# A change to a kernel

A Trainium2 kernel in raw Bass. Each change is traced through the code before it is run; then its result is given, and at the end why.

## The inputs

From the reference program:

~~~python
kernel_name = 'mk_dlrm_tower_d1_rec_r8_e5a876'
~~~

The reference program's inputs, by name, type and shape:

~~~text
dense_ctx: float32 [512, 16]
ids: int32 [512, 40]
tbl_0: float32 [1000, 16]
tbl_1: float32 [12500, 16]
tbl_2: float32 [125000, 16]
tbl_3: float32 [125000, 16]
tbl_4: float32 [1250, 16]
tbl_5: float32 [125000, 16]
tbl_6: float32 [12500, 16]
tbl_7: float32 [1000, 16]
tbl_8: float32 [125000, 16]
tbl_9: float32 [12500, 16]
tbl_10: float32 [1000, 16]
tbl_11: float32 [12500, 16]
tbl_12: float32 [125000, 16]
tbl_13: float32 [12500, 16]
tbl_14: float32 [1000, 16]
tbl_15: float32 [1250, 16]
tbl_16: float32 [1250, 16]
tbl_17: float32 [1250, 16]
tbl_18: float32 [125000, 16]
tbl_19: float32 [1250, 16]
tbl_20: float32 [12500, 16]
tbl_21: float32 [1000, 16]
tbl_22: float32 [12500, 16]
tbl_23: float32 [12500, 16]
tbl_24: float32 [1250, 16]
tbl_25: float32 [125000, 16]
tbl_26: float32 [12500, 16]
tbl_27: float32 [125000, 16]
tbl_28: float32 [12500, 16]
tbl_29: float32 [125000, 16]
tbl_30: float32 [1000, 16]
tbl_31: float32 [1000, 16]
tbl_32: float32 [1250, 16]
tbl_33: float32 [1250, 16]
tbl_34: float32 [1000, 16]
tbl_35: float32 [125000, 16]
tbl_36: float32 [125000, 16]
tbl_37: float32 [1250, 16]
tbl_38: float32 [1250, 16]
tbl_39: float32 [125000, 16]
W_top1: float32 [400, 512]
b_top1: float32 [512]
W_top2: float32 [512, 256]
b_top2: float32 [256]
W_top3: float32 [256, 1]
L0_rec_k0: float32 [128, 40, 40]
L0_rec_k1: float32 [128, 128, 40]
L0_rec_k2: float32 [128, 128, 40]
~~~

## The kernel

This version passes the check below. Parts that the changes do not touch are left out, as marked.

~~~python
from contextlib import ExitStack
import concourse.bass as bass
from concourse import mybir
B, M, D, H = 512, 40, 16, 128
P = 128
BT = B // P
DG = 4
GROUPS = D // DG
COLS = DG * P
SH = 3
LOW = 64
ROWS = SH * M
NPAIR = (M // 2 + 1) // SH
MB = COLS // H
NB = M // MB
NE = NB // 2
KB = P // D
NK = D
GW = KB * M + KB
F1, F2 = 512, 256
ND = 16
O1, O2 = F1 // P, F2 // P
MACS = NE * MB
# ... lines 24 to 26 left out
ALU = mybir.AluOpType
ACT = mybir.ActivationFunctionType
AX = mybir.AxisListType
def build(nc, ids, tables, dense_t, k0a, k0b, k1, k2, w1, w1d, b1, w2, b2, w3, ident_in, mask_in, select_in, out):
    with ExitStack() as ctx:
        def sb(name, shape, dt=F32):
            return ctx.enter_context(nc.sbuf_tensor(name, shape, dt))
        def sem(name):
            return ctx.enter_context(nc.semaphore(name))
# ... lines 36 to 38 left out
        k1_hi = sb("k1_hi", [H, M * H], F32R)
        k1_lo = sb("k1_lo", [H, M * H], F32R)
# ... lines 41 to 44 left out
        b1_sb = sb("b1_sb", [P, O1])
        b2_sb = sb("b2_sb", [P, O2])
        ident = sb("ident", [P, P])
        mask = sb("mask", [P, KB])
        idx = sb("idx", [P, M], I32)
        emb_raw = sb("emb_raw", [P, M * D])
# ... lines 51 to 64 left out
        scaled = sb("scaled", [P, 2, NE * COLS])
        sums = sb("sums", [P, 2, 2 * MB, H])
# ... lines 67 to 70 left out
        scratch = nc.dram_tensor("x2_scratch", [P, D * H], F32, kind="Internal").ap()
        h1_sb = x2_g[:, 0:F1].rearrange("p (o b) -> p o b", o=O1)
        h2_sb = x2_g[:, F1:F1 + F2].rearrange("p (o b) -> p o b", o=O2)
# ... lines 74 to 82 left out
        ps = [ctx.enter_context(nc.psum_tensor(n, [P, COLS], F32))
              for n in ("ps_yd0", "ps_yd1", "ps_ya0", "ps_ya1", "ps_s0", "ps_s1", "ps_x1", "ps_tail")]
        ps_yd, ps_ya, ps_s, ps_x1, ps_tail = ps[0:2], ps[2:4], ps[4:6], ps[6], ps[7]
        idx_in = sem("idx_in")
# ... lines 87 to 89 left out
        gathered = sem("gathered")
# ... lines 91 to 97 left out
        emb_ready = sem("emb_ready")
        scal_ready = sem("scal_ready")
# ... lines 100 to 112 left out
        yd_full = sem("yd_full")
        ya_full = sem("ya_full")
        mac_done = sem("mac_done")
        scaled_ready = sem("scaled_ready")
        pool_added = sem("pool_added")
        x2_ready = sem("x2_ready")
# ... lines 119 to 125 left out
        z0_ready = sem("z0_ready")
# ... lines 127 to 130 left out
        h1_full = sem("h1_full")
        h1_ready = sem("h1_ready")
        h2_full = sem("h2_full")
        h2_ready = sem("h2_ready")
# ... lines 135 to 142 left out
        def scalar_of(m, d):
            return emb_sc[:, m * D + d:m * D + d + 1]
# ... lines 145 to 147 left out
        def _(sp):
            sp.dma_start(idx[:], ids[0:P, :]).then_inc(idx_in, 16)
            for dst, src in ((ident, ident_in), (mask, mask_in)):
                sp.dma_start(dst[:], src).then_inc(small_in, 16)
            for dst, src in ((pairs, k0a), (pairs_b, k0b), (select_stage, select_in)):
                sp.dma_start(dst, src).then_inc(small_in, 16)
            sp.dma_start(k1_stage, k1).then_inc(k1_in, 16)
            for dst, src in ((k2_sb, k2), (w1_sb, w1), (w2_sb, w2), (w3_sb, w3),
                             (b1_sb, b1), (b2_sb, b2)):
                sp.dma_start(dst[:], src).then_inc(late_in, 16)
            sp.dma_start(w1d_sb, w1d).then_inc(late_in, 16)
            def store_x2(bt, dq):
                g = bt * GROUPS + dq
                sp.wait_ge(x2_ready, (g + 1) * DG)
                sp.nop(nofuse=True)
                if dq == 0:
                    sp.wait_ge(x2g_in, bt * 16)
                    sp.nop(nofuse=True)
                sl = slice(dq * DG * H, (dq + 1) * DG * H)
# ... lines 167 to 192 left out
            def iteration(bt, tail):
                if tail:
                    store_x2(bt - 1, GROUPS - 1)
                    load_x2_g(bt - 1)
                store_x2(bt, 0)
                store_x2(bt, 1)
                lay_blocks(bt)
                store_x2(bt, 2)
                if tail:
                    store_y(bt - 1)
# ... lines 203 to 209 left out
        def _(pe):
            def x0_columns(L, t, dq):
                if dq == 0:
                    pe.wait_ge(emb_ready, t + 1)
                pe.wait_ge(prod_ready, L * NPAIR)
                pe.nop(nofuse=True)
                for i in range(DG):
                    ins = pe.transpose(ps_s[0][0:M, i * P:(i + 1) * P], emb_v[:, :, dq * DG + i], ident[:])
                ins.then_inc(x0_full, 1)
            def first_fields(L):
                pe.wait_ge(x0l_ready, L + 1)
                pe.matmul(ps_s[0][0:ROWS, :], select[:, 0:ROWS], x0_split[:],
                          start=True, stop=True).then_inc(rep_full, 1)
            def second_fields(L, t):
                if t == 1:
                    pe.wait_ge(rep_ready, L + 1)
                elif t > 1:
                    pe.wait_ge(prod_ready, L * NPAIR + t - 1)
                pe.matmul(ps_s[(t + 1) % 2][0:ROWS, :], select[:, (t + 1) * ROWS:(t + 2) * ROWS], x0_split[:],
                          start=True, stop=True).then_inc(shift_full, 1)
            def pair_matmul(L, t):
                if t == 0:
                    pe.wait_ge(x1_ready, L)
                pe.wait_ge(prodl_ready, L * NPAIR + t + 1)
                ks = slice(t * H, (t + 1) * H)
                pe.matmul(ps_x1[:], pairs_hi[:, ks], prod_hi[:, t % 2, :], start=(t == 0), stop=False)
                pe.matmul(ps_x1[:], pairs_lo[:, ks], prod_hi[:, t % 2, :], start=False, stop=False)
                pe.matmul(ps_x1[:], pairs_hi[:, ks], prod_lo[:, t % 2, :],
                          start=False, stop=(t == NPAIR - 1)).then_inc(pair_mm, 1)
            def bank(g, j, n):
                q = NB * j + n
                e = q // 2
                side, full, read = ((ps_yd, yd_full, mac_done), (ps_ya, ya_full, scaled_ready))[q % 2]
                if n == 0:
                    pe.wait_ge(x1l_ready, g * DG + j + 1)
                if not (isinstance(g, int) and g == 0 and e < 2):
                    done = g * (DG * NE) + e - 1
                    pe.wait_ge(read, done * MB if q % 2 == 0 else done)
                y = side[e % 2]
                hi, lo = x1_hi[:, j * P:(j + 1) * P], x1_lo[:, j * P:(j + 1) * P]
                ks = slice(n * COLS, (n + 1) * COLS)
                pe.matmul(y[:], hi, k1_hi[:, ks], start=True, stop=False)
                pe.matmul(y[:], hi, k1_lo[:, ks], start=False, stop=False)
                ins = pe.matmul(y[:], lo, k1_hi[:, ks], start=False, stop=True)
                ins.then_inc(full, 1)
            def gram_block(t, k, banks=(ps_tail,)):
                if k == 0:
                    pe.wait_ge(x0g_ready, 2 * (t + 1))
                    pe.wait_ge(x2g_in, 16 * (t + 1))
                    pe.wait_ge(blocks_in, 16 * KB * (t + 1))
                elif k >= len(banks):
                    pe.wait_ge(gram_ready, t * NK + k - len(banks) + 1)
                pe.matmul(banks[k % len(banks)][:, 0:GW], x2_g[:, k * H:(k + 1) * H], blocks[:, k, :],
                          start=True, stop=True).then_inc(gram_full, 1)
            def x0_blocks(bt, half):
                if half == 0:
                    pe.wait_ge(x0h_ready, (bt + 1) * GROUPS)
                    pe.nop(nofuse=True)
                    pe.wait_ge(gram_ready, bt * NK)
                    pe.nop(nofuse=True)
                else:
                    pe.wait_ge(x0g_ready, 2 * bt + 1)
                    pe.nop(nofuse=True)
                for i in range(NK // 2):
                    k = half * (NK // 2) + i
                    ins = pe.transpose(ps_tail[:, i * M:(i + 1) * M], x0_t[:, k * P:(k + 1) * P],
                                       ident[0:M, 0:M])
                ins.then_inc(x0g_full, 1)
            def layer2(t, m0, m1, last=False):
                if m0 == 0:
                    pe.wait_ge(gram_ready, (t + 1) * NK)
                    if not last:
                        pe.wait_ge(x0g_ready, 2 * (t + 2))
                for m in range(m0, m1):
                    ins = pe.matmul(ps_tail[:, 0:P].rearrange("o (k b) -> o k b", k=NK), k2_sb[:, m * H:(m + 1) * H],
                                    gram_v[:, :, :, m], start=(m == 0), stop=(m == M - 1))
                if m1 == M:
                    ins.then_inc(z2_full, 1)
# ... lines 288 to 301 left out
            def mlp2(t, o):
                if o == 0:
                    pe.wait_ge(h1_ready, t + 1)
                for i in range(O1):
                    ins = pe.matmul(ps_tail[:, o * P:(o + 1) * P], w2_sb[:, i, o * P:(o + 1) * P],
                                    h1_sb[:, i, :], start=(i == 0), stop=(i == O1 - 1))
                if o == O2 - 1:
                    ins.then_inc(h2_full, 1)
            def mlp3(t):
                pe.wait_ge(h2_ready, t + 1)
                for i in range(O2):
                    ins = pe.matmul(ps_tail[0:1, 0:P], w3_sb[:, i:i + 1], h2_sb[:, i, :],
                                    start=(i == 0), stop=(i == O2 - 1))
                ins.then_inc(y_full, 1)
            def iteration(bt, tail, more):
                for dq in range(GROUPS):
                    g = bt * GROUPS + dq
                    L = g + 1
                    ahead = more or dq < GROUPS - 1
                    for j in range(DG):
                        for n in range(NB):
                            q = NB * j + n
                            bank(g, j, n)
                            if ahead and q == 0:
                                first_fields(L)
                            if ahead and q % 4 == 1 and q < 4 * NPAIR:
                                second_fields(L, q // 4)
                            if ahead and q % 4 == 3 and 1 <= q // 4 <= NPAIR:
                                pair_matmul(L, q // 4 - 1)
                            if q == 33 and (more or dq < GROUPS - 2):
                                x0_columns(L + 1, bt + (dq + 2) // GROUPS, (dq + 2) % GROUPS)
                            if tail and dq == 1 and q % 2 == 1 and 3 <= q < 3 + 2 * NK:
                                gram_block(bt - 1, (q - 3) // 2)
                            if dq == 2 and q in (4, 8):
                                x0_blocks(bt, q // 4 - 1)
                            if tail and dq == 2 and 12 <= q < 32:
                                layer2(bt - 1, (q - 12) * M // 20, (q - 11) * M // 20)
                            if tail and dq == 3 and q in (5, 7, 9, 11):
                                mlp1(bt - 1, (q - 5) // 2)
                            if tail and dq == 3 and q in (17, 19):
                                mlp2(bt - 1, (q - 17) // 2)
                            if tail and dq == 3 and q == 25:
                                mlp3(bt - 1)
# ... lines 345 to 371 left out
        def _(dve):
            def macs(g, dq, j, e):
                dve.wait_ge(yd_full, g * (DG * NE) + j * NE + e + 1)
                y = ps_yd[(j * NE + e) % 2]
                for i in range(MB):
                    m = 2 * e * MB + i
                    acc = sums[:, j % 2, i, :]
                    yi = y[:, i * H:(i + 1) * H]
                    s = scalar_of(m, dq * DG + j)
                    if e == 0:
                        ins = dve.tensor_scalar(acc, yi, s, None, ALU.mult)
                    else:
                        dve.wait_ge(mac_done, g * (DG * MACS) + j * MACS + (e - 1) * MB + i + 1)
                        ins = dve.scalar_tensor_tensor(out=acc, in0=yi, scalar=s, in1=acc, op0=ALU.mult, op1=ALU.add)
                    ins.then_inc(mac_done, 1)
            def reduce_x2(g, dq, j):
                tile = g * DG + j
                dve.wait_ge(mac_done, (tile + 1) * MACS)
                dve.wait_ge(pool_added, (tile + 1) * (NE - 1))
                if dq == GROUPS - 1:
                    dve.wait_ge(x2_stored, g * 16)
                elif not (isinstance(g, int) and g < GROUPS):
                    dve.wait_ge(x2_stored, (g - GROUPS + 1) * 16)
                d = dq * DG + j
                dve.tensor_reduce(x2_t[:, d * H:(d + 1) * H], sums[:, j % 2].rearrange("p s o -> p o s"),
                                  AX.X, ALU.add).then_inc(x2_ready, 1)
            def product(L, t):
                dve.wait_ge(shift_full, L * NPAIR + t + 1)
                if t == 0:
                    dve.wait_ge(rep_ready, L + 1)
                if t < 2:
                    dve.wait_ge(prodl_ready, L * NPAIR)
                else:
                    dve.wait_ge(prodl_ready, L * NPAIR + t - 1)
                dve.tensor_tensor(prod[:, t % 2, :], ps_s[(t + 1) % 2][0:ROWS, :], x0_rep[:],
                                  ALU.mult).then_inc(prod_ready, 1)
            def product_low(L, t):
                n = L * NPAIR + t
                dve.wait_ge(prodh_ready, n + 1)
                dve.tensor_tensor(prod_lo[:, t % 2, :], prod[:, t % 2, :], prod_hi[:, t % 2, :].bitcast(F32),
                                  ALU.subtract).then_inc(prodl_ready, 1)
            def x0_low(L):
                dve.wait_ge(x0h_ready, L + 1)
                dve.tensor_tensor(x0_split[LOW:LOW + M, :], ps_s[0][0:M, :], x0_split[0:M, :].bitcast(F32),
                                  ALU.subtract).then_inc(x0l_ready, 1)
            def x1_low(L, j0, j1):
                dve.wait_ge(x1h_ready, L * DG + j1)
                cs = slice(j0 * P, j1 * P)
                dve.tensor_tensor(x1_lo[:, cs], x1_sb[:, cs], x1_hi[:, cs].bitcast(F32),
                                  ALU.subtract).then_inc(x1l_ready, j1 - j0)
            def z0_sum(L, dq):
                dve.wait_ge(x1_ready, L + 1)
                dve.tensor_reduce(z0_part[:, dq, :], x1_sb[:].rearrange("h (d b) -> h b d", d=DG),
                                  AX.X, ALU.add).then_inc(z0_parts, 1)
            def z0_total(t):
                dve.wait_ge(h1_full, t)
                dve.wait_ge(z0_parts, (t + 1) * GROUPS)
                dve.tensor_reduce(z0_sb[:], z0_part[:].rearrange("h q b -> h b q"), AX.X,
                                  ALU.add).then_inc(z0_ready, 1)
            def iteration(bt, more):
                for dq in range(GROUPS):
                    g = bt * GROUPS + dq
                    L, dq1 = g + 1, (dq + 1) % GROUPS
                    ahead = more or dq < GROUPS - 1
                    dve.wait_ge(scal_ready, g + 1)
                    for j in range(DG):
                        for e in range(NE):
                            a = j * NE + e
                            macs(g, dq, j, e)
                            if a == 1:
                                x1_low(g, DG - 1, DG)
                            if ahead and a % 2 == 1 and a < 2 * NPAIR:
                                product(L, a // 2)
                            if ahead and a % 2 == 0 and 1 <= a // 2 <= NPAIR:
                                product_low(L, a // 2 - 1)
                            if e == 1 and j > 0:
                                reduce_x2(g, dq, j - 1)
                            if e == 1 and j == 0 and not (isinstance(g, int) and g == 0):
                                reduce_x2(g - 1, (dq - 1) % GROUPS, DG - 1)
                            if a == 16 and dq == GROUPS - 1:
                                z0_total(bt)
                            if a == 17 and ahead:
                                if dq1 == 0:
                                    dve.wait_ge(z0_ready, bt + 1)
                                z0_sum(L, dq1)
                                x1_low(L, 0, DG - 1)
                            if a == 18 and (more or dq < GROUPS - 2):
                                x0_low(L + 1)
            dve.memset(x0_split[:].bitcast(F32), 0.0).then_inc(split_zeroed, 1)
            dve.memset(blocks[:], 0.0).then_inc(blocks_zeroed, 1)
            dve.wait_ge(small_in, 16 * 5)
            dve.tensor_tensor(pairs, pairs, pairs_b, ALU.add).then_inc(pairs_ready, 1)
            dve.wait_ge(blocks_zeroed, 1)
            dve.tensor_copy(blocks[:, :, KB * M:GW], mask[:].unsqueeze(1).to_broadcast([P, NK, KB])).then_inc(blocks_init, 1)
            dve.wait_ge(k1h_ready, 1)
            dve.tensor_tensor(k1_lo[:], k1_stage, k1_hi[:].bitcast(F32), ALU.subtract).then_inc(k1l_ready, 1)
            dve.wait_ge(halves_ready, 2)
            dve.tensor_tensor(pairs_lo[:], pairs, pairs_hi[:].bitcast(F32), ALU.subtract).then_inc(halves_ready, 1)
# ... lines 470 to 484 left out
        def _(act):
            def scale_bank(g, dq, j, a):
                e = a - j * NE
                tile = g * DG + j
                act.wait_ge(ya_full, g * (DG * NE) + a + 1)
                if not (isinstance(g, int) and g * DG + j < 2):
                    act.wait_ge(pool_added, (tile - 1) * (NE - 1))
                y = ps_ya[a % 2]
                for i in range(MB):
                    m = (2 * e + 1) * MB + i
                    at = e * COLS + i * H
                    ins = act.activation(scaled[:, j % 2, at:at + H], y[:, i * H:(i + 1) * H], ACT.Copy,
                                         scale=scalar_of(m, dq * DG + j))
                ins.then_inc(scaled_ready, 1)
            def x0_out(L, t, dq):
                act.wait_ge(x0_full, L + 1)
                act.wait_ge(shift_full, L * NPAIR)
                act.activation(x0_split[0:M, :], ps_s[0][0:M, :], ACT.Copy)
                if dq == 0:
                    act.wait_ge(x0g_full, 2 * t)
                act.activation(x0t_v[:, dq * DG:(dq + 1) * DG, :],
                               ps_s[0][0:M, :].rearrange("m (d b) -> m d b", d=DG), ACT.Copy).then_inc(x0h_ready, 1)
            def replicas_out(L):
                act.wait_ge(rep_full, L + 1)
                act.wait_ge(prod_ready, L * NPAIR)
                act.activation(x0_rep[:], ps_s[0][0:ROWS, :], ACT.Copy).then_inc(rep_ready, 1)
            def product_high(L, t):
                n = L * NPAIR + t
                act.wait_ge(prod_ready, n + 1)
                if t < 2:
                    act.wait_ge(pair_mm, L * NPAIR)
                else:
                    act.wait_ge(pair_mm, n - 1)
                act.activation(prod_hi[:, t % 2, :], prod[:, t % 2, :], ACT.Copy).then_inc(prodh_ready, 1)
            def x1_out(L):
                act.wait_ge(pair_mm, (L + 1) * NPAIR)
                act.wait_ge(z0_parts, L)
                act.wait_ge(x1l_ready, L * DG)
                act.activation(x1_sb[:], ps_x1[:], ACT.Copy).then_inc(x1_ready, 1)
            def x1_high(L, j0, j1):
                act.wait_ge(x1_ready, L + 1)
                if not (isinstance(L, int) and L == 0):
                    act.wait_ge(ya_full, (L - 1) * (DG * NE) + j1 * NE)
                cs = slice(j0 * P, j1 * P)
                act.activation(x1_hi[:, cs], x1_sb[:, cs], ACT.Copy).then_inc(x1h_ready, j1 - j0)
            def take_embeddings(t):
                act.wait_ge(gathered, (t + 1) * M * 16)
                act.wait_ge(x0_full, t * GROUPS)
                act.wait_ge(scal_ready, t * GROUPS)
                act.activation(emb[:], emb_raw[:], ACT.Copy).then_inc(emb_ready, 1)
            def take_scalars(t, dq):
                act.wait_ge(emb_ready, t + 1)
                if not (isinstance(t, int) and t == 0):
                    act.wait_ge(mac_done, ((t - 1) * GROUPS + dq + 1) * DG * MACS)
                ds = slice(dq * DG, (dq + 1) * DG)
                act.activation(sc_v[:, :, ds], emb_v[:, 0:M, ds], ACT.Copy).then_inc(scal_ready, 1)
            def x0g_out(bt, half):
                act.wait_ge(x0g_full, 2 * bt + half + 1)
                act.wait_ge(blocks_in, 16 * KB * bt)
                w = NK // 2 * M
                act.activation(x0_g[:, half * w:(half + 1) * w], ps_tail[:, 0:w], ACT.Copy).then_inc(x0g_ready, 1)
            def gram_out(t, k, banks=(ps_tail,)):
                act.wait_ge(gram_full, t * NK + k + 1)
                act.activation(gram[:, k, :], banks[k % len(banks)][:, 0:GW], ACT.Copy).then_inc(gram_ready, 1)
            def z2_out(t):
                act.wait_ge(z2_full, t + 1)
                act.activation(z2_sb, ps_tail[:, 0:P], ACT.Copy).then_inc(z2_ready, 1)
            def relu(t, full, ready, dst, bias, n):
                act.wait_ge(full, t + 1)
                for o in range(n):
                    ins = act.activation(dst[:, o, :], ps_tail[:, o * P:(o + 1) * P], ACT.Relu, bias=bias[:, o:o + 1])
                ins.then_inc(ready, 1)
            def y_out(t):
                act.wait_ge(y_full, t + 1)
                act.activation(y_sb, ps_tail[0:1, 0:P], ACT.Copy).then_inc(y_ready, 1)
            def iteration(bt, tail, more):
                for dq in range(GROUPS):
                    g = bt * GROUPS + dq
                    L, dq1 = g + 1, (dq + 1) % GROUPS
                    ahead = more or dq < GROUPS - 1
                    if dq == 0 and more:
                        act.dma_start(idx[:], ids[bass.ds((bt + 1) * P, P), :]).then_inc(idx_in, 16)
                    for j in range(DG):
                        for e in range(NE):
                            a = j * NE + e
                            if a == 0:
                                act.wait_ge(scal_ready, g + 1)
                            scale_bank(g, dq, j, a)
                            if a == 0:
                                x1_high(g, DG - 1, DG)
                            if a == 0 and ahead:
                                replicas_out(L)
                            if ahead and a % 2 == 1 and a < 2 * NPAIR:
                                product_high(L, a // 2)
                            if a == 14 and dq == 2 and more:
                                take_embeddings(bt + 1)
                            if a == 6 and dq == 3 and more:
                                for s in range(3):
                                    take_scalars(bt + 1, s)
                            if a == 6 and dq == 0:
                                if tail:
                                    take_scalars(bt, 3)
                            if tail and dq == 1 and 1 <= a < 1 + NK:
                                gram_out(bt - 1, a - 1)
                            if dq == 2 and a in (2, 4):
                                x0g_out(bt, a // 2 - 1)
                            if tail and dq == 2 and a == 16:
                                z2_out(bt - 1)
                            if tail and dq == 3 and a == 6:
                                relu(bt - 1, h1_full, h1_ready, h1_sb, b1_sb, O1)
                            if tail and dq == 3 and a == 10:
                                relu(bt - 1, h2_full, h2_ready, h2_sb, b2_sb, O2)
                            if tail and dq == 3 and a == 13:
                                y_out(bt - 1)
                            if a == 16 and ahead:
                                x1_out(L)
                                x1_high(L, 0, DG - 1)
                            if a == 17 and (more or dq < GROUPS - 2):
                                x0_out(L + 1, bt + (dq + 2) // GROUPS, (dq + 2) % GROUPS)
            act.wait_ge(small_in, 16 * 5)
            act.activation(select[:], select_stage, ACT.Copy).then_inc(halves_ready, 1)
            act.wait_ge(pairs_ready, 1)
            act.activation(pairs_hi[:], pairs, ACT.Copy).then_inc(halves_ready, 1)
            act.wait_ge(k1_in, 16)
            act.activation(k1_hi[:], k1_stage, ACT.Copy).then_inc(k1h_ready, 1)
            take_embeddings(0)
            for s in range(GROUPS):
# ... lines 612 to 634 left out
        def _(pool):
            def gather(t, f):
                if f == 0:
                    pool.wait_ge(idx_in, 16 * (t + 1))
                    pool.nop(nofuse=True)
                    pool.wait_ge(emb_ready, t)
                    pool.nop(nofuse=True)
                pool.indirect_dma_start(emb_raw[:, f * D:(f + 1) * D], None, tables[f],
                                        bass.IndirectOffsetOnAxis(ap=idx[:, f:f + 1], axis=0)).then_inc(gathered, 16)
            def iteration(bt, more):
                for dq in range(GROUPS):
                    g = bt * GROUPS + dq
                    for j in range(DG):
                        tile = g * DG + j
                        dst = sums[:, j % 2, MB:2 * MB, :].rearrange("p s o -> p (s o)")
                        for e in range(1, NE):
                            pool.wait_ge(scaled_ready, g * (DG * NE) + j * NE + e + 1)
                            src = scaled[:, j % 2, e * COLS:(e + 1) * COLS]
                            if e == 1:
                                if not (isinstance(g, int) and g * DG + j < 2):
                                    pool.wait_ge(x2_ready, tile - 1)
                                other = scaled[:, j % 2, 0:COLS]
                            else:
                                pool.wait_ge(pool_added, tile * (NE - 1) + e - 1)
                                other = dst
                            pool.tensor_tensor(dst, src, other, ALU.add).then_inc(pool_added, 1)
                            slot = j * (NE - 1) + e - 1
                            f = dq * 15 + slot - 1
                            if more and dq < 3 and 1 <= slot and f < min(M, 15 * (dq + 1)):
                                gather(bt + 1, f)
            for f in range(M):
                gather(0, f)
            iteration(0, True)
            with pool.Fori(1, BT - 1) as bt:
                iteration(bt, True)
            iteration(BT - 1, False)
def select_rows(np):
    i, j = np.tile(np.arange(M), SH), np.repeat(np.arange(SH), M)
    fields = np.concatenate([(i - NPAIR * j) % M] + [(i + t) % M for t in range(NPAIR)])
    out = np.zeros((LOW + M, fields.size), np.float32)
    for at in (0, LOW):
        out[at + fields, np.arange(fields.size)] = 1.0
    return out
def kernel(**inputs):
# ... lines 679 to 683 left out
    i, j = np.tile(np.arange(M), SH), np.repeat(np.arange(SH), M)
# ... lines 685 to 708 left out
    tables = {f"tbl_{f}": a[f"tbl_{f}"] for f in range(M)}
    nc = bacc.Bacc("TRN2", target_bir_lowering=False, num_devices=1)
    def dram(name, array):
        return nc.dram_tensor(name, array.shape, mybir.dt.from_np(array.dtype), kind="ExternalInput").ap()
    args = {name: dram(name, array) for name, array in arrays.items()}
    tabs = [dram(name, array) for name, array in tables.items()]
    out = nc.dram_tensor("out", [B, 1], F32, kind="ExternalOutput").ap()
    build(nc, tables=tabs, out=out, **args)
# ... lines 717 to 719 left out
~~~

## The check

Each version is built for the chip and then run in the instruction-level simulator with its race detector on. The run must end, and the outputs must be finite and agree with the reference within bounds. A version can fail by a data race, a semaphore race, a deadlock, NaN or inf, wrong values, a read of memory that it has not written, or a refusal by the build. The simulator fills memory that was never written with NaN and refuses most reads of bytes that still belong to an earlier tile. The race detector takes semaphore waits and drains, with what follows from them, as order. Queue order serves between TensorE's matmuls and transposes, except in the row-tile case below; on another engine it does not order a compute instruction's write after an earlier compute instruction's read, whatever the distance. It also counts as data races, when nothing orders them, two engines on one PSUM bank and 32-partition quadrant, reads included; two matmuls from different row tiles of one tiling mode into one bank and quadrant; and two Pool instructions in which different Q7 cores both read or both write the same 16 partitions, the cores being counted from each operand's start partition. A wait on an engine's compute instruction covers its earlier compute instructions. Most reads of SBUF or PSUM bytes last written under another tensor's name are refused, padding included.

## Change 1, to the kernel above

~~~diff
--- before.py
+++ after.py
@@ -13,14 +13,22 @@
 NPAIR = (M // 2 + 1) // SH
 MB = COLS // H
 NB = M // MB
-NE = NB // 2
+NQ = DG * NB
+READERS = ("VSVSVSVSVS", "VSVSSVSVSS")
+OWNER = "".join(READERS[j % 2] for j in range(DG))
+RANK = [OWNER[:q].count(OWNER[q]) for q in range(NQ)]
+V_AT = [OWNER[:NB * j].count("V") for j in range(DG + 1)]
+S_AT = [OWNER[:NB * j].count("S") for j in range(DG + 1)]
+ADD_AT = [S_AT[j] - j for j in range(DG + 1)]
+NV, NS, NADD = V_AT[DG], S_AT[DG], ADD_AT[DG]
+MAXADD = max(ADD_AT[j + 1] - ADD_AT[j] for j in range(DG))
+GATHER_AT = (0, 10, 22, 34, M)
 KB = P // D
 NK = D
 GW = KB * M + KB
 F1, F2 = 512, 256
 ND = 16
 O1, O2 = F1 // P, F2 // P
-MACS = NE * MB
 F32 = mybir.dt.float32
 F32R = mybir.dt.float32r
 I32 = mybir.dt.int32
@@ -62,7 +70,7 @@
         x1_lo = sb("x1_lo", [H, COLS], F32R)
         z0_part = sb("z0_part", [H, GROUPS, P])
         z0_sb = sb("z0_sb", [H, P])
-        scaled = sb("scaled", [P, 2, NE * COLS])
+        scaled = sb("scaled", [P, 2, MAXADD * COLS])
         sums = sb("sums", [P, 2, 2 * MB, H])
         x2_t = sb("x2_t", [P, D * H])
         x2_g = sb("x2_g", [P, NK * H])
@@ -81,8 +89,8 @@
         pairs = x2_t[0:ROWS, (NPAIR + 1) * ROWS:(NPAIR + 1) * ROWS + NPAIR * H]
         k1_stage = scaled[:].rearrange("p a c -> p (a c)")
         ps = [ctx.enter_context(nc.psum_tensor(n, [P, COLS], F32))
-              for n in ("ps_yd0", "ps_yd1", "ps_ya0", "ps_ya1", "ps_s0", "ps_s1", "ps_x1", "ps_tail")]
-        ps_yd, ps_ya, ps_s, ps_x1, ps_tail = ps[0:2], ps[2:4], ps[4:6], ps[6], ps[7]
+              for n in ("ps_yv0", "ps_yv1", "ps_ys0", "ps_ys1", "ps_s0", "ps_s1", "ps_x1", "ps_tail")]
+        ps_yv, ps_ys, ps_s, ps_x1, ps_tail = ps[0:2], ps[2:4], ps[4:6], ps[6], ps[7]
         idx_in = sem("idx_in")
         small_in = sem("small_in")
         k1_in = sem("k1_in")
@@ -110,8 +118,8 @@
         x1_ready = sem("x1_ready")
         x1h_ready = sem("x1h_ready")
         x1l_ready = sem("x1l_ready")
-        yd_full = sem("yd_full")
-        ya_full = sem("ya_full")
+        yv_full = sem("yv_full")
+        ys_full = sem("ys_full")
         mac_done = sem("mac_done")
         scaled_ready = sem("scaled_ready")
         pool_added = sem("pool_added")
@@ -146,7 +154,6 @@
         block = ctx.enter_context(nc.Block())
         @block.sync
         def _(sp):
-            sp.dma_start(idx[:], ids[0:P, :]).then_inc(idx_in, 16)
             for dst, src in ((ident, ident_in), (mask, mask_in)):
                 sp.dma_start(dst[:], src).then_inc(small_in, 16)
             for dst, src in ((pairs, k0a), (pairs_b, k0b), (select_stage, select_in)):
@@ -236,22 +243,21 @@
                 pe.matmul(ps_x1[:], pairs_lo[:, ks], prod_hi[:, t % 2, :], start=False, stop=False)
                 pe.matmul(ps_x1[:], pairs_hi[:, ks], prod_lo[:, t % 2, :],
                           start=False, stop=(t == NPAIR - 1)).then_inc(pair_mm, 1)
-            def bank(g, j, n):
-                q = NB * j + n
-                e = q // 2
-                side, full, read = ((ps_yd, yd_full, mac_done), (ps_ya, ya_full, scaled_ready))[q % 2]
+            def bank(g, q):
+                j, n, e = q // NB, q % NB, RANK[q]
                 if n == 0:
                     pe.wait_ge(x1l_ready, g * DG + j + 1)
                 if not (isinstance(g, int) and g == 0 and e < 2):
-                    done = g * (DG * NE) + e - 1
-                    pe.wait_ge(read, done * MB if q % 2 == 0 else done)
-                y = side[e % 2]
+                    if OWNER[q] == "V":
+                        pe.wait_ge(mac_done, (g * NV + e - 1) * MB)
+                    else:
+                        pe.wait_ge(scaled_ready, g * NS + e - 1)
+                y, full = (ps_yv, yv_full) if OWNER[q] == "V" else (ps_ys, ys_full)
                 hi, lo = x1_hi[:, j * P:(j + 1) * P], x1_lo[:, j * P:(j + 1) * P]
                 ks = slice(n * COLS, (n + 1) * COLS)
-                pe.matmul(y[:], hi, k1_hi[:, ks], start=True, stop=False)
-                pe.matmul(y[:], hi, k1_lo[:, ks], start=False, stop=False)
-                ins = pe.matmul(y[:], lo, k1_hi[:, ks], start=False, stop=True)
-                ins.then_inc(full, 1)
+                pe.matmul(y[e % 2][:], hi, k1_hi[:, ks], start=True, stop=False)
+                pe.matmul(y[e % 2][:], hi, k1_lo[:, ks], start=False, stop=False)
+                pe.matmul(y[e % 2][:], lo, k1_hi[:, ks], start=False, stop=True).then_inc(full, 1)
             def gram_block(t, k, banks=(ps_tail,)):
                 if k == 0:
                     pe.wait_ge(x0g_ready, 2 * (t + 1))
@@ -318,30 +324,28 @@
                     g = bt * GROUPS + dq
                     L = g + 1
                     ahead = more or dq < GROUPS - 1
-                    for j in range(DG):
-                        for n in range(NB):
-                            q = NB * j + n
-                            bank(g, j, n)
-                            if ahead and q == 0:
-                                first_fields(L)
-                            if ahead and q % 4 == 1 and q < 4 * NPAIR:
-                                second_fields(L, q // 4)
-                            if ahead and q % 4 == 3 and 1 <= q // 4 <= NPAIR:
-                                pair_matmul(L, q // 4 - 1)
-                            if q == 33 and (more or dq < GROUPS - 2):
-                                x0_columns(L + 1, bt + (dq + 2) // GROUPS, (dq + 2) % GROUPS)
-                            if tail and dq == 1 and q % 2 == 1 and 3 <= q < 3 + 2 * NK:
-                                gram_block(bt - 1, (q - 3) // 2)
-                            if dq == 2 and q in (4, 8):
-                                x0_blocks(bt, q // 4 - 1)
-                            if tail and dq == 2 and 12 <= q < 32:
-                                layer2(bt - 1, (q - 12) * M // 20, (q - 11) * M // 20)
-                            if tail and dq == 3 and q in (5, 7, 9, 11):
-                                mlp1(bt - 1, (q - 5) // 2)
-                            if tail and dq == 3 and q in (17, 19):
-                                mlp2(bt - 1, (q - 17) // 2)
-                            if tail and dq == 3 and q == 25:
-                                mlp3(bt - 1)
+                    for q in range(NQ):
+                        bank(g, q)
+                        if ahead and q == 0:
+                            first_fields(L)
+                        if ahead and q % 4 == 1 and q < 4 * NPAIR:
+                            second_fields(L, q // 4)
+                        if ahead and q % 4 == 3 and 1 <= q // 4 <= NPAIR:
+                            pair_matmul(L, q // 4 - 1)
+                        if q == 33 and (more or dq < GROUPS - 2):
+                            x0_columns(L + 1, bt + (dq + 2) // GROUPS, (dq + 2) % GROUPS)
+                        if tail and dq == 1 and q % 2 == 1 and 3 <= q < 3 + 2 * NK:
+                            gram_block(bt - 1, (q - 3) // 2)
+                        if dq == 2 and q in (4, 8):
+                            x0_blocks(bt, q // 4 - 1)
+                        if tail and dq == 2 and 12 <= q < 32:
+                            layer2(bt - 1, (q - 12) * M // 20, (q - 11) * M // 20)
+                        if tail and dq == 3 and q in (5, 7, 9, 11):
+                            mlp1(bt - 1, (q - 5) // 2)
+                        if tail and dq == 3 and q in (17, 19):
+                            mlp2(bt - 1, (q - 17) // 2)
+                        if tail and dq == 3 and q == 25:
+                            mlp3(bt - 1)
             pe.wait_ge(small_in, 16 * 5)
             x0_columns(0, 0, 0)
             pe.wait_ge(halves_ready, 3)
@@ -370,24 +374,22 @@
             mlp3(t)
         @block.vector
         def _(dve):
-            def macs(g, dq, j, e):
-                dve.wait_ge(yd_full, g * (DG * NE) + j * NE + e + 1)
-                y = ps_yd[(j * NE + e) % 2]
+            def macs(g, dq, q):
+                j, n, e = q // NB, q % NB, RANK[q]
+                dve.wait_ge(yv_full, g * NV + e + 1)
                 for i in range(MB):
-                    m = 2 * e * MB + i
                     acc = sums[:, j % 2, i, :]
-                    yi = y[:, i * H:(i + 1) * H]
-                    s = scalar_of(m, dq * DG + j)
-                    if e == 0:
-                        ins = dve.tensor_scalar(acc, yi, s, None, ALU.mult)
+                    y = ps_yv[e % 2][:, i * H:(i + 1) * H]
+                    s = scalar_of(n * MB + i, dq * DG + j)
+                    if e == V_AT[j]:
+                        ins = dve.tensor_scalar(acc, y, s, None, ALU.mult)
                     else:
-                        dve.wait_ge(mac_done, g * (DG * MACS) + j * MACS + (e - 1) * MB + i + 1)
-                        ins = dve.scalar_tensor_tensor(out=acc, in0=yi, scalar=s, in1=acc, op0=ALU.mult, op1=ALU.add)
+                        dve.wait_ge(mac_done, (g * NV + e - 1) * MB + i + 1)
+                        ins = dve.scalar_tensor_tensor(out=acc, in0=y, scalar=s, in1=acc, op0=ALU.mult, op1=ALU.add)
                     ins.then_inc(mac_done, 1)
             def reduce_x2(g, dq, j):
-                tile = g * DG + j
-                dve.wait_ge(mac_done, (tile + 1) * MACS)
-                dve.wait_ge(pool_added, (tile + 1) * (NE - 1))
+                dve.wait_ge(mac_done, (g * NV + V_AT[j + 1]) * MB)
+                dve.wait_ge(pool_added, g * NADD + ADD_AT[j + 1])
                 if dq == GROUPS - 1:
                     dve.wait_ge(x2_stored, g * 16)
                 elif not (isinstance(g, int) and g < GROUPS):
@@ -434,29 +436,31 @@
                     L, dq1 = g + 1, (dq + 1) % GROUPS
                     ahead = more or dq < GROUPS - 1
                     dve.wait_ge(scal_ready, g + 1)
-                    for j in range(DG):
-                        for e in range(NE):
-                            a = j * NE + e
-                            macs(g, dq, j, e)
-                            if a == 1:
-                                x1_low(g, DG - 1, DG)
-                            if ahead and a % 2 == 1 and a < 2 * NPAIR:
-                                product(L, a // 2)
-                            if ahead and a % 2 == 0 and 1 <= a // 2 <= NPAIR:
-                                product_low(L, a // 2 - 1)
-                            if e == 1 and j > 0:
-                                reduce_x2(g, dq, j - 1)
-                            if e == 1 and j == 0 and not (isinstance(g, int) and g == 0):
-                                reduce_x2(g - 1, (dq - 1) % GROUPS, DG - 1)
-                            if a == 16 and dq == GROUPS - 1:
-                                z0_total(bt)
-                            if a == 17 and ahead:
-                                if dq1 == 0:
-                                    dve.wait_ge(z0_ready, bt + 1)
-                                z0_sum(L, dq1)
-                                x1_low(L, 0, DG - 1)
-                            if a == 18 and (more or dq < GROUPS - 2):
-                                x0_low(L + 1)
+                    for q in range(NQ):
+                        if OWNER[q] == "V":
+                            macs(g, dq, q)
+                        if q % 2:
+                            continue
+                        a = q // 2
+                        if a == 1:
+                            x1_low(g, DG - 1, DG)
+                        if ahead and a % 2 == 1 and a < 2 * NPAIR:
+                            product(L, a // 2)
+                        if ahead and a % 2 == 0 and 1 <= a // 2 <= NPAIR:
+                            product_low(L, a // 2 - 1)
+                        if q % NB == 2 and q > NB:
+                            reduce_x2(g, dq, q // NB - 1)
+                        if q == 2 and not (isinstance(g, int) and g == 0):
+                            reduce_x2(g - 1, (dq - 1) % GROUPS, DG - 1)
+                        if a == 16 and dq == GROUPS - 1:
+                            z0_total(bt)
+                        if a == 17 and ahead:
+                            if dq1 == 0:
+                                dve.wait_ge(z0_ready, bt + 1)
+                            z0_sum(L, dq1)
+                            x1_low(L, 0, DG - 1)
+                        if a == 18 and (more or dq < GROUPS - 2):
+                            x0_low(L + 1)
             dve.memset(x0_split[:].bitcast(F32), 0.0).then_inc(split_zeroed, 1)
             dve.memset(blocks[:], 0.0).then_inc(blocks_zeroed, 1)
             dve.wait_ge(small_in, 16 * 5)
@@ -483,18 +487,24 @@
             reduce_x2(BT * GROUPS - 1, GROUPS - 1, DG - 1)
         @block.scalar
         def _(act):
-            def scale_bank(g, dq, j, a):
-                e = a - j * NE
-                tile = g * DG + j
-                act.wait_ge(ya_full, g * (DG * NE) + a + 1)
-                if not (isinstance(g, int) and g * DG + j < 2):
-                    act.wait_ge(pool_added, (tile - 1) * (NE - 1))
-                y = ps_ya[a % 2]
+            def scale_bank(g, dq, q):
+                j, n, e = q // NB, q % NB, RANK[q]
+                act.wait_ge(ys_full, g * NS + e + 1)
+                first = e == S_AT[j]
+                if first:
+                    dst = sums[:, j % 2, MB:2 * MB, :].rearrange("p s o -> p (s o)")
+                else:
+                    dst = scaled[:, j % 2, (e - S_AT[j] - 1) * COLS:(e - S_AT[j]) * COLS]
+                if not (isinstance(g, int) and g == 0 and j < 2):
+                    if first:
+                        act.wait_ge(x2_ready, g * DG + j - 1)
+                    elif j < 2:
+                        act.wait_ge(pool_added, (g - 1) * NADD + ADD_AT[j + DG - 1])
+                    else:
+                        act.wait_ge(pool_added, g * NADD + ADD_AT[j - 1])
                 for i in range(MB):
-                    m = (2 * e + 1) * MB + i
-                    at = e * COLS + i * H
-                    ins = act.activation(scaled[:, j % 2, at:at + H], y[:, i * H:(i + 1) * H], ACT.Copy,
-                                         scale=scalar_of(m, dq * DG + j))
+                    ins = act.activation(dst[:, i * H:(i + 1) * H], ps_ys[e % 2][:, i * H:(i + 1) * H], ACT.Copy,
+                                         scale=scalar_of(n * MB + i, dq * DG + j))
                 ins.then_inc(scaled_ready, 1)
             def x0_out(L, t, dq):
                 act.wait_ge(x0_full, L + 1)
@@ -524,7 +534,7 @@
             def x1_high(L, j0, j1):
                 act.wait_ge(x1_ready, L + 1)
                 if not (isinstance(L, int) and L == 0):
-                    act.wait_ge(ya_full, (L - 1) * (DG * NE) + j1 * NE)
+                    act.wait_ge(ys_full, (L - 1) * NS + S_AT[j1])
                 cs = slice(j0 * P, j1 * P)
                 act.activation(x1_hi[:, cs], x1_sb[:, cs], ACT.Copy).then_inc(x1h_ready, j1 - j0)
             def take_embeddings(t):
@@ -535,7 +545,7 @@
             def take_scalars(t, dq):
                 act.wait_ge(emb_ready, t + 1)
                 if not (isinstance(t, int) and t == 0):
-                    act.wait_ge(mac_done, ((t - 1) * GROUPS + dq + 1) * DG * MACS)
+                    act.wait_ge(mac_done, ((t - 1) * GROUPS + dq + 1) * NV * MB)
                 ds = slice(dq * DG, (dq + 1) * DG)
                 act.activation(sc_v[:, :, ds], emb_v[:, 0:M, ds], ACT.Copy).then_inc(scal_ready, 1)
             def x0g_out(bt, half):
@@ -562,45 +572,44 @@
                     g = bt * GROUPS + dq
                     L, dq1 = g + 1, (dq + 1) % GROUPS
                     ahead = more or dq < GROUPS - 1
-                    if dq == 0 and more:
-                        act.dma_start(idx[:], ids[bass.ds((bt + 1) * P, P), :]).then_inc(idx_in, 16)
-                    for j in range(DG):
-                        for e in range(NE):
-                            a = j * NE + e
-                            if a == 0:
-                                act.wait_ge(scal_ready, g + 1)
-                            scale_bank(g, dq, j, a)
-                            if a == 0:
-                                x1_high(g, DG - 1, DG)
-                            if a == 0 and ahead:
-                                replicas_out(L)
-                            if ahead and a % 2 == 1 and a < 2 * NPAIR:
-                                product_high(L, a // 2)
-                            if a == 14 and dq == 2 and more:
-                                take_embeddings(bt + 1)
-                            if a == 6 and dq == 3 and more:
-                                for s in range(3):
-                                    take_scalars(bt + 1, s)
-                            if a == 6 and dq == 0:
-                                if tail:
-                                    take_scalars(bt, 3)
-                            if tail and dq == 1 and 1 <= a < 1 + NK:
-                                gram_out(bt - 1, a - 1)
-                            if dq == 2 and a in (2, 4):
-                                x0g_out(bt, a // 2 - 1)
-                            if tail and dq == 2 and a == 16:
-                                z2_out(bt - 1)
-                            if tail and dq == 3 and a == 6:
-                                relu(bt - 1, h1_full, h1_ready, h1_sb, b1_sb, O1)
-                            if tail and dq == 3 and a == 10:
-                                relu(bt - 1, h2_full, h2_ready, h2_sb, b2_sb, O2)
-                            if tail and dq == 3 and a == 13:
-                                y_out(bt - 1)
-                            if a == 16 and ahead:
-                                x1_out(L)
-                                x1_high(L, 0, DG - 1)
-                            if a == 17 and (more or dq < GROUPS - 2):
-                                x0_out(L + 1, bt + (dq + 2) // GROUPS, (dq + 2) % GROUPS)
+                    act.wait_ge(scal_ready, g + 1)
+                    for q in range(NQ):
+                        if OWNER[q] == "S":
+                            scale_bank(g, dq, q)
+                        if q % 2 == 0:
+                            continue
+                        a = q // 2
+                        if a == 0:
+                            x1_high(g, DG - 1, DG)
+                        if a == 0 and ahead:
+                            replicas_out(L)
+                        if ahead and a % 2 == 1 and a < 2 * NPAIR:
+                            product_high(L, a // 2)
+                        if a == 14 and dq == 2 and more:
+                            take_embeddings(bt + 1)
+                        if a == 6 and dq == 3 and more:
+                            for s in range(3):
+                                take_scalars(bt + 1, s)
+                        if a == 6 and dq == 0:
+                            if tail:
+                                take_scalars(bt, 3)
+                        if tail and dq == 1 and 1 <= a < 1 + NK:
+                            gram_out(bt - 1, a - 1)
+                        if dq == 2 and a in (2, 4):
+                            x0g_out(bt, a // 2 - 1)
+                        if tail and dq == 2 and a == 16:
+                            z2_out(bt - 1)
+                        if tail and dq == 3 and a == 6:
+                            relu(bt - 1, h1_full, h1_ready, h1_sb, b1_sb, O1)
+                        if tail and dq == 3 and a == 10:
+                            relu(bt - 1, h2_full, h2_ready, h2_sb, b2_sb, O2)
+                        if tail and dq == 3 and a == 13:
+                            y_out(bt - 1)
+                        if a == 16 and ahead:
+                            x1_out(L)
+                            x1_high(L, 0, DG - 1)
+                        if a == 17 and (more or dq < GROUPS - 2):
+                            x0_out(L + 1, bt + (dq + 2) // GROUPS, (dq + 2) % GROUPS)
             act.wait_ge(small_in, 16 * 5)
             act.activation(select[:], select_stage, ACT.Copy).then_inc(halves_ready, 1)
             act.wait_ge(pairs_ready, 1)
@@ -633,41 +642,55 @@
             y_out(t)
         @block.gpsimd
         def _(pool):
-            def gather(t, f):
-                if f == 0:
-                    pool.wait_ge(idx_in, 16 * (t + 1))
-                    pool.nop(nofuse=True)
-                    pool.wait_ge(emb_ready, t)
-                    pool.nop(nofuse=True)
-                pool.indirect_dma_start(emb_raw[:, f * D:(f + 1) * D], None, tables[f],
-                                        bass.IndirectOffsetOnAxis(ap=idx[:, f:f + 1], axis=0)).then_inc(gathered, 16)
-            def iteration(bt, more):
-                for dq in range(GROUPS):
-                    g = bt * GROUPS + dq
-                    for j in range(DG):
-                        tile = g * DG + j
-                        dst = sums[:, j % 2, MB:2 * MB, :].rearrange("p s o -> p (s o)")
-                        for e in range(1, NE):
-                            pool.wait_ge(scaled_ready, g * (DG * NE) + j * NE + e + 1)
-                            src = scaled[:, j % 2, e * COLS:(e + 1) * COLS]
-                            if e == 1:
-                                if not (isinstance(g, int) and g * DG + j < 2):
-                                    pool.wait_ge(x2_ready, tile - 1)
-                                other = scaled[:, j % 2, 0:COLS]
-                            else:
-                                pool.wait_ge(pool_added, tile * (NE - 1) + e - 1)
-                                other = dst
-                            pool.tensor_tensor(dst, src, other, ALU.add).then_inc(pool_added, 1)
-                            slot = j * (NE - 1) + e - 1
-                            f = dq * 15 + slot - 1
-                            if more and dq < 3 and 1 <= slot and f < min(M, 15 * (dq + 1)):
-                                gather(bt + 1, f)
-            for f in range(M):
-                gather(0, f)
-            iteration(0, True)
-            with pool.Fori(1, BT - 1) as bt:
-                iteration(bt, True)
-            iteration(BT - 1, False)
+            def gathers(t, f0, f1):
+                for f in range(f0, f1):
+                    pool.indirect_dma_start(emb_raw[:, f * D:(f + 1) * D], None, tables[f],
+                                            bass.IndirectOffsetOnAxis(ap=idx[:, f:f + 1], axis=0)).then_inc(gathered, 16)
+            def load_idx(t):
+                pool.wait_ge(gathered, t * M * 16)
+                pool.nop(nofuse=True)
+                pool.dma_start(idx[:], ids[bass.ds(t * P, P), :]).then_inc(idx_in, 16)
+            def may_gather(t):
+                pool.wait_ge(idx_in, 16 * (t + 1))
+                pool.nop(nofuse=True)
+                pool.wait_ge(emb_ready, t)
+                pool.nop(nofuse=True)
+            def group(bt, dq, fetch):
+                g = bt * GROUPS + dq
+                far = dq == GROUPS - 1
+                f0, f1 = GATHER_AT[(dq + 1) % GROUPS], GATHER_AT[(dq + 1) % GROUPS + 1]
+                at = 3 if dq == GROUPS - 2 else 6
+                if fetch and far:
+                    load_idx(bt + 2)
+                for j in range(DG):
+                    dst = sums[:, j % 2, MB:2 * MB, :].rearrange("p s o -> p (s o)")
+                    for e in range(1, S_AT[j + 1] - S_AT[j]):
+                        slot = ADD_AT[j] + e - 1
+                        pool.wait_ge(scaled_ready, g * NS + S_AT[j] + e + 1)
+                        if e > 1:
+                            pool.wait_ge(pool_added, g * NADD + slot)
+                        pool.tensor_tensor(dst, dst, scaled[:, j % 2, (e - 1) * COLS:e * COLS],
+                                           ALU.add).then_inc(pool_added, 1)
+                        if fetch and far and slot == 5:
+                            may_gather(bt + 2)
+                        f = f0 + slot - at
+                        if fetch and f0 <= f < f1:
+                            gathers(bt + 2 if far else bt + 1, f, f + 1)
+            pool.dma_start(idx[:], ids[0:P, :]).then_inc(idx_in, 16)
+            pool.wait_ge(idx_in, 16)
+            gathers(0, 0, M)
+            load_idx(1)
+            may_gather(1)
+            gathers(1, 0, GATHER_AT[1])
+            for dq in range(GROUPS - 1):
+                group(0, dq, True)
+            with pool.Fori(0, BT - 2) as bt:
+                group(bt, GROUPS - 1, True)
+                for dq in range(GROUPS - 1):
+                    group(bt + 1, dq, True)
+            group(BT - 2, GROUPS - 1, False)
+            for dq in range(GROUPS):
+                group(BT - 1, dq, False)
 def select_rows(np):
     i, j = np.tile(np.arange(M), SH), np.repeat(np.arange(SH), M)
     fields = np.concatenate([(i - NPAIR * j) % M] + [(i + t) % M for t in range(NPAIR)])
~~~

### Trace

1. The hunks in order.
   - Constants: READERS, OWNER, RANK, V_AT, S_AT, ADD_AT, MAXADD and GATHER_AT replace NE and MACS.
   - `scaled` is resized by MAXADD. PSUM names and full semaphores become yv/ys.
   - SP loses the first idx load. PE `bank(g, q)` picks its bank and waits from OWNER and RANK, and the PE loop is flattened.
   - DVE `macs` and `reduce_x2` get new counts and a flat loop with events at even q.
   - ACT `scale_bank` writes its first bank of a tile into `sums`. `x1_high` and `take_scalars` get new counts, events sit at odd q, and the idx load is removed.
   - Pool is rewritten: `gathers`, `load_idx`, `may_gather`, `group`, and a loop from 0 to BT-2.

2. Constants by hand. NB = 10 and NQ = 40. The strings hold 5 V and 5 S, then 4 V and 6 S. V_AT = [0,5,9,14,18], S_AT = [0,5,11,16,22], ADD_AT = [0,4,9,13,18]; NV = 18, NS = 22, NADD = 18, MAXADD = 5. `scaled` stays at 2·2560 elements, so the `k1_stage` view still holds M·H = 5120. Space does not grow.

3. Do the two banks of a side keep alternating across groups? NV and NS are both even, so `e % 2` continues. PE waits `mac_done >= (g * NV + e - 1) * MB`, meaning all V banks up to global index G-2 are read, which is the last use of that bank. For g=1, e=0 this is 68: banks 0 to 16, where 16 is the previous even one. For S, `scaled_ready >= g * NS + e - 1` is 21 at g=1, e=0: banks 0 to 20. Both match. Skipping g=0, e<2 is right for the first uses.

4. DVE accumulation. `yv_full >= g * NV + e + 1` names bank e exactly. The read of acc waits `(g * NV + e - 1) * MB + i + 1`, the increment of the preceding V bank's slot i; at j=1, e=6 that is 20+i+1, bank 5, the tile's first. The scalar m = n·4+i agrees with the k1 slice at n·COLS.
   Could the first write of a tile race with the reduce of tile T-2, both on DVE? That reduce is issued at n=2 of tile T-1. In a type-1 tile, V banks 5 and 7 follow; the macs at 7 wait for mac_done of those at 5, issued after the reduce, and so cover it. In a type-0 tile the macs at 6 wait for those at 4. Ordered.

5. `reduce_x2` waits `(g * NV + V_AT[j + 1]) * MB` and `g * NADD + ADD_AT[j + 1]`. For g=0, j=1: 36 macs and 9 adds. For the last, g=15, j=3: 1152 and 288, which are the totals. The Pool adds read ACT's first-bank result, so pool_added covers that write also.

6. ACT's new write to `sums[:, j % 2, MB:2 * MB]`. Who last touched it? Pool added into it and DVE reduced it in tile T-2. The wait `x2_ready >= g * DG + j - 1` means T-1 reduces, tile T-2 included; that reduce had waited for its Pool adds. At g=1, j=0 the value is 3: tiles 0 to 2. Tiles 0 and 1 have no predecessor.
   For `scaled`, j<2 waits `(g-1) * NADD + ADD_AT[j+3]`: 13 or 18, the ends of tiles 2 and 3. Otherwise `ADD_AT[j-1]` gives 4 at j=2 and 9 at j=3, the ends of tiles 0 and 1. Slots run 0 to 3 or 0 to 4, within MAXADD.

7. Pool adds. e=1 reads dst and slot 0 and waits `scaled_ready >= g*NS + S_AT[j] + 2`, covering both the first bank and the second. e=2 and up wait for `slot` earlier adds. At g=0, j=1, e=5: slot 8, scaled_ready 11, pool_added 8. The e=1 add has no Pool wait, but its dst was freed through x2_ready and ACT. Both inputs are SBUF and start at partition 0.

8. x1 operands. `x1_high` waits `ys_full >= (L-1) * NS + S_AT[j1]`. Is the last S bank of a tile also its last bank? Both strings end in S, so the count closes at n=9, and PE completes matmuls in program order. The V banks before it are therefore finished too.

9. `take_scalars` overwrites what both readers use. For DVE, `((t-1)*GROUPS+dq+1)*NV*MB` is the end of that group. For ACT's own earlier reads, it sits after `scale_bank(13)`, which is S in the string; that bank waits `(g-1)*18+18` adds, and these follow all scale reads of the previous group. Covered.

10. Gather schedule. dq=0 issues f = 10 to 21 at slots 6 to 17, dq=1 issues 22 to 33, dq=2 issues 34 to 39 at slots 3 to 8, and dq=3 issues 0 to 9 of bt+2 at slots 6 to 15. Each field appears once. The loop gives bt = 0 and 1, so t reaches 2 and 3; the remaining groups fetch nothing.
   Does idx get overwritten while a gather uses it? `load_idx(t)` waits `gathered >= t*M*16`, the exact total issued so far: 640, 1280, 1920. Gathers for t follow `idx_in >= 16*(t+1)` and `emb_ready >= t`, so emb_raw is released by the copy of t-1. Could later gathers satisfy ACT's wait `(t+1)*640`? Those of t+1 need emb_ready t+1, which comes after that wait. No semaphore race. The first load is followed by `pool.wait_ge(idx_in, 16)` without a nop; the wait still stands ahead of the first gather in the sequencer, which takes a semaphore wait before dispatch.

11. Can the shifted owners produce a cycle? PE at an S bank looks back at least 3 positions (14 to 11, 16 to 13, 19 to 16), at a V bank at least 4. `product(t)` at DVE 4t+2 needs PE 4t+1; `product_high` at ACT 4t+3 needs it; `product_low` is at 4t+4 and `pair_matmul` at 4t+7. Every need named here points to a smaller position. `take_embeddings` at dq 2, q=29 needs Pool slot 8, which needs scale at q=19. `may_gather(bt+2)` needs that earlier emb_ready. The reduce at q=12 needs scale at q=9. `x1_out` at 33 needs PE 31. gram, layer2 and mlp events keep their q, and all ACT events are at odd q, DVE ones at even q, executed whoever owns the bank. No cycle.

12. Left-out lines (PE, DVE and ACT prologues and tails, stage views, `mlp1`, `store_x2` internals) might use old names; they are not visible, and nothing printed shows such a use.

13. Weighing. All counts close at first, middle and last trips. The riskiest new access is ACT's write into the Pool half of `sums`; it is closed by `act.wait_ge(x2_ready, g * DG + j - 1)`. The next riskiest is reloading idx, closed by `pool.wait_ge(gathered, t * M * 16)`. The forecast is that the version passes.

Verdict before the run: it passes the check (chance of passing: 88 in 100).

### Result

The version passed the check.

## Why change 1 passed

A near version deadlocked:

~~~text
DeadlockException: Deadlock detected!
simulate(): machine quiescent with 7 timeline(s) still parked — deadlock:
  Core 0: ACT waits for PL, PL waits for ACT.
  The program has branches, so an instruction said to be still to come may never run.
  Core 0: ACT is stuck at I-7668 (EventSemaphore, just before kernel.py:544): gathered (Sem104) is 1232 and must be >= 1280. PL I-10196 (DMACopy, kernel.py:647) would add 16, but comes 2 instructions after I-10193, where PL is stuck; 42 more instructions would add to it.
[cut]
~~~

From that version to this one:

~~~diff
--- before.py
+++ after.py
@@ -23,5 +23,5 @@
 NV, NS, NADD = V_AT[DG], S_AT[DG], ADD_AT[DG]
 MAXADD = max(ADD_AT[j + 1] - ADD_AT[j] for j in range(DG))
-NG = M // GROUPS
+GATHER_AT = (0, 10, 22, 34, M)
 KB = P // D
 NK = D
@@ -659,4 +659,6 @@
                 g = bt * GROUPS + dq
                 far = dq == GROUPS - 1
+                f0, f1 = GATHER_AT[(dq + 1) % GROUPS], GATHER_AT[(dq + 1) % GROUPS + 1]
+                at = 3 if dq == GROUPS - 2 else 6
                 if fetch and far:
                     load_idx(bt + 2)
@@ -672,6 +674,6 @@
                         if fetch and far and slot == 5:
                             may_gather(bt + 2)
-                        if fetch and 6 <= slot < 6 + NG:
-                            f = slot - 6 if far else (dq + 1) * NG + slot - 6
+                        f = f0 + slot - at
+                        if fetch and f0 <= f < f1:
                             gathers(bt + 2 if far else bt + 1, f, f + 1)
             pool.dma_start(idx[:], ids[0:P, :]).then_inc(idx_in, 16)
@@ -680,5 +682,5 @@
             load_idx(1)
             may_gather(1)
-            gathers(1, 0, NG)
+            gathers(1, 0, GATHER_AT[1])
             for dq in range(GROUPS - 1):
                 group(0, dq, True)
~~~

The easiest place to break is the cycle between ACT and Pool around `take_embeddings(bt + 1)`. ACT runs it in group dq 2 at `a == 14`, position q = 29, and waits for `gathered` at `(t + 1) * M * 16`. Pool issues the gathers between its adds, and each add waits for `scaled_ready`, which ACT raises. So all 40 gathers of the tile must hang on banks that ACT scales by q = 29.

The near version placed f = 30 to 39 in dq 2 at slots 6 to 15. Slot 13 is the first add of tile j = 3 (`ADD_AT[3]` = 13), and its banks start at q = 30. Gathers 37, 38 and 39 therefore came after an add that needs ACT beyond q = 29. The message agrees: 1232 = 77 × 16, three short of 1280. That the parked Pool wait is the slot 13 `scaled_ready` wait is likely; the message does not name its semaphore.

Here `GATHER_AT = (0, 10, 22, 34, M)` leaves six gathers for dq 2, and `at = 3 if dq == GROUPS - 2 else 6` puts them at slots 3 to 8. Slot 8 needs `scaled_ready` `g * NS` + 11, which is the S bank at q = 19, before q = 29. The other groups use slots 6 to 17 and 6 to 15, within NADD = 18. The rule comes from the code's waits and the message.

On a chip. No chip run of this version is shown, and a pass in the simulator leaves that open.

The trace in hindsight. Step 11 decided it: "needs Pool slot 8, which needs scale at q=19". Step 10 supplied the slots, 3 to 8 for fields 34 to 39. Recounting gives the same figures, and the near version's 1232 against 1280 shows what a later slot does. The closing step ranks the `sums` write and the idx reload as the riskiest places and does not rank this cycle, though step 11 had closed it.

Step 12 rested on left-out lines: the prologues, tails, `mlp1` and the inside of `store_x2`. The pass settles in the simulator that they fit the new names and counts. It also settles there the doubt in step 10 about the first `pool.wait_ge(idx_in, 16)` without a nop.

To carry over. When DMA issues are interleaved with compute on one queue and another engine waits for their total, find the last issue before that wait and check that the compute ahead of it needs nothing the waiting engine does later.
